# A change to a kernel

A Trainium2 kernel in raw Bass. Each change is traced through the code before it is run; then its result is given, and at the end why.

## The inputs

From the reference program:

~~~python
kernel_name = 'mk_lm_tower_d2_tok_ids768_r4_0ce7c9'
~~~

The reference program's inputs, by name, type and shape:

~~~text
x: int32 [4, 1024]
L0_tok_weight: float32 [192, 50257]
L0_attn_W_qkv: float32 [12, 16, 48]
L0_attn_b_qkv: float32 [12, 48]
L0_attn_W_out: float32 [192, 192]
L0_attn_b_out: float32 [192]
L0_ffn_router_w: float32 [192, 8]
L0_ffn_router_b: float32 [8]
L0_ffn_w1: float32 [8, 192, 512]
L0_ffn_w2: float32 [8, 192, 512]
L0_ffn_w3: float32 [8, 512, 192]
L1_attn_w_qkv: float32 [576, 192]
L1_attn_b_qkv: float32 [576]
L1_attn_w_proj: float32 [192, 192]
L1_attn_b_proj: float32 [192]
L1_attn_projection: float32 [64, 16]
L1_ffn_w_router: float32 [8, 192]
L1_ffn_expert_bias: float32 [8]
L1_ffn_Wg: float32 [8, 384, 192]
L1_ffn_Wu: float32 [8, 384, 192]
L1_ffn_Wd: float32 [8, 192, 384]
L1_ffn_sg: float32 [384, 192]
L1_ffn_su: float32 [384, 192]
L1_ffn_sd: float32 [192, 384]
~~~

## The kernel

This version passes the check below. Parts that the changes do not touch are left out, as marked.

~~~python
# ... lines 1 to 4 stand in the diff
F32 = mybir.dt.float32
BF16 = mybir.dt.bfloat16
I32 = mybir.dt.int32
U32 = mybir.dt.uint32
ALU = mybir.AluOpType
ACT = mybir.ActivationFunctionType
AX = mybir.AxisListType
P = 128
D = 192
DB = D - P
B, S = 4, 1024
T = B * S
NT = T // P
CT = 4
CHUNK = CT * P
TB = S // P
H, HD = 12, 16
GH = 4
NG = H // GH
GD = GH * HD
E = 8
# ... lines 26 to 30 left out
SK = len(Q_STACK) * HD
M_FEAT = 64
KERNEL_EPS = 0.001
F0, F1 = 512, 384
# ... lines 35 to 51 stand in the diff
    def __call__(self, ins):
        self.n += 1
        ins.then_inc(self.sem, 1)
        self.eng.wait_ge(self.sem, START + self.base + self.n)
def sems(new_sem, names):
    return {n: new_sem(n) for n in names.split()}
def layer_norm_stats(nc, dve, link, tiles, stats, mv, var_eps, var_ready):
    dve.nop(nofuse=True)
    for j, tile in enumerate(tiles):
# ... lines 61 to 63 left out
    for j in range(len(tiles)):
# ... lines 65 to 77 left out
def pipeline(eng, turns, start, step, finish):
    start()
    step((0, 0), None, (1, 0))
    with eng.Fori(0, turns - 1) as i:
# ... lines 82 to 84 left out
    finish()
def load_stacks(eng, s, b, g):
    for which, (stack, order) in enumerate(((s.q_stack, Q_STACK), (s.k_stack, K_STACK))):
        for k, part in enumerate(order):
# ... lines 89 to 97 stand in the diff
        ids = sb("ids", [P, NT], I32)
        w_a = sb("w_a", [P, 2, P])
        w_b = sb("w_b", [DB, P])
        wv_a = sb("wv_a", [P, D])
        wv_b = sb("wv_b", [DB + 1, D])
        bias = sb("bias", [P, 3])
# ... lines 104 to 106 left out
        std = sb("std", [P, 2, CT])
        tmp = sb("tmp", [P, 2, CT])
        xn = sb("xn", [P, 2, CT, D])
        xt_a = sb("xt_a", [P, 2, CHUNK])
        xt_b = sb("xt_b", [DB + 1, 2, CHUNK])
# ... lines 112 to 122 stand in the diff
        def _(pool):
            nc.gpsimd.memset(s.ident[:], 0.0).then_inc(m["ep_pool_link"], 1)
            pool.wait_ge(m["ep_pool_link"], START + 1)
            nc.gpsimd.affine_select(out=s.ident[:], in_=s.ident[:], compare_op=ALU.not_equal, fill=1.0, base=0,
                                    pattern=[[-1, P]], channel_multiplier=1).then_inc(m["ep_ident"], 1)
            pool.wait_ge(m["ep_ids"], START + 16)
            GATHERED_AHEAD = 3
            for chunk in range(-GATHERED_AHEAD, NT // CT):
                for t in range((chunk + GATHERED_AHEAD) * CT, min((chunk + GATHERED_AHEAD + 1) * CT, NT)):
                    if t >= TB:
                        pool.wait_ge(gathered[t % TB], 16 * (t // TB))
                    pool.indirect_dma_start(out=h[:, t, :], out_offset=None, in_=a["table"],
                                            in_offset=bass.IndirectOffsetOnAxis(ap=ids[:, t:t + 1], axis=0)
                                            ).then_inc(gathered[t % TB], 16)
                for r in range(3 if chunk >= 0 else 0):
                    k, u = divmod(chunk, 2)
                    pool.wait_ge(two["middle"][u], START + 3 * k + r + 1)
                    nc.gpsimd.tensor_tensor(parts[:, u, r, 2, :], rest[:, u, r, :], parts[:, u, r, 1, :],
                                            ALU.subtract).then_inc(two["low"][u], 1)
        @block.sync
        def _(sp):
            sp.dma_start(ids[:], a["ids"]).then_inc(m["ep_ids"], 16)
# ... lines 145 to 150 stand in the diff
                    cols = slice(u * CHUNK, (u + 1) * CHUNK)
                    for r, (src, which, row) in enumerate(((slice(0, P), 0, 0), (slice(0, P), 1, 0),
                                                           (slice(0, DB), 0, P), (slice(DB, P), 1, P))):
                        n = src.stop - src.start
                        dst = s.qk_parts[which, :, bass.ds(b * D + row, n), cols]
                        sp.dma_start(dst.rearrange("c r t -> r c t"),
                                     parts[src, u, min(r, 2), :, :]).then_inc(two["sent"][u], 16)
            for u in range(2):
                sp.wait_ge(two["sent"][u], START + 4 * 16 * B)
        @block.vector
        def _(dve):
            nc.vector.memset(xt_b[DB:DB + 1, :, :], 1.0).then_inc(m["ep_ones"], 1)
            def tiles_of(u, k):
                return [h[:, k * TB + (u * CT + j), :] for j in range(CT)]
            def chain(u, k):
                return Chain(dve, m["ep_link"], 7, 2 * k + u)
            def statistics(u, k, link):
                for j in range(CT):
                    dve.wait_ge(gathered[u * CT + j], 16 * (k + 1))
                layer_norm_stats(nc, dve, link, tiles_of(u, k), stats[:, u], mv[:, u], var_eps[:, u], two["var"][u])
            def normalise(u, k, link):
                dve.wait_ge(two["std"][u], START + k + 1)
                dve.wait_ge(two["xt_ps"][u], START + k)
                layer_norm_apply(nc, link, tiles_of(u, k), xn[:, u], mv[:, u], var_eps[:, u], std[:, u],
                                 tmp[:, u]).then_inc(two["xn"][u], 1)
# ... lines 176 to 181 left out
                nc.vector.tensor_copy(parts[:, u, r, 1, :], rest[:, u, r, :]).then_inc(two["middle"][u], 1)
# ... lines 183 to 203 left out
        def _(act):
# ... lines 205 to 217 left out
            def step(this, prev, nxt):
                u, k = this
                for r in range(3):
# ... lines 221 to 224 left out
                    nc.scalar.activation(parts[:, u, r, 0, :], ps[:, PS_QK + r, :], ACT.Identity,
                                         bias=bias[:, r:r + 1]).then_inc(two["high"][u], 1)
# ... lines 227 to 236 left out
        def _(pe):
# ... lines 238 to 240 left out
            def transpose(u, k, prev):
                pe.wait_ge(two["xn"][u], START + k + 1)
                if prev:
                    pe.wait_ge(two["xt"][prev[0]], START + 2 * (prev[1] + 1))
# ... lines 245 to 247 left out
                last.then_inc(two["xt_ps"][u], 1)
            def step(this, prev, nxt):
                u, k = this
                pe.wait_ge(two["xt"][u], START + 2 * (k + 1))
                for r in range(3):
                    if prev:
                        pe.wait_ge(two["high"][prev[0]], START + 3 * prev[1] + r + 1)
                    if r < 2:
                        last = nc.tensor.matmul(ps[:, PS_QK + r, :], w_a[:, r, :], xt_a[:, u, :], start=True, stop=True)
                    else:
                        last = nc.tensor.matmul(ps[:, PS_QK + r, :], w_b[:], xt_b[0:DB, u, :], start=True, stop=True)
                    last.then_inc(m["ep_qk_ps"], 1)
                for half in range(2):
                    pe.wait_ge(m["ep_v_left"], START + 2 * (2 * k + u))
                    for j in range(2):
                        toks = slice((2 * half + j) * P, (2 * half + j + 1) * P)
                        dst = ps[:, PS_V + half, j * D:(j + 1) * D]
                        nc.tensor.matmul(dst, xt_a[:, u, toks], wv_a[:], start=True, stop=False)
                        last = nc.tensor.matmul(dst, xt_b[:, u, toks], wv_b[:], start=False, stop=True)
                    last.then_inc(two["v_ps"][u], 1)
# ... lines 268 to 276 stand in the diff
        HALF = 512
        SLOTS = 3
        OUT = 4 + SLOTS
        STEPS = 2 * TB
        W = 32
        IT = HALF // P
        qst, kst, loaded = s.q_stack, s.k_stack, s.loaded
        v_ext = sb("v_ext", [P, NG, TB, GH, W])
        probs = sb("probs", [P, 2, GH, HALF])
        out_t = sb("out_t", [P, 2, HALF])
        half_max = sb("half_max", [P, NG, GH, TB, 2])
        row_max = sb("row_max", [P, NG, GH, TB])
# ... lines 289 to 307 stand in the diff
        UNITS = GH * TB * 2
        AHEAD = 5
        PER = UNITS // STEPS
        before = max_units(0, 0, UNITS) + [("rows", 0, 0), ("rows", 0, 1)] + max_units(1, 0, AHEAD * PER)
        def step_units(g, st, last):
            n1, n2 = g + 1, g + 2
            split, tail = [], []
            if st < STEPS - AHEAD:
                if not (last and n1 >= NG):
                    split = max_units(n1 % NG, (AHEAD + st) * PER, (AHEAD + st + 1) * PER)
            elif not (last and n2 >= NG):
                k = st - (STEPS - AHEAD)
                split = max_units(n2 % NG, k * PER, (k + 1) * PER)
# ... lines 321 to 335 left out
        def turns(eng, body):
            with eng.Fori(0, B - 1) as b:
                body(b, False)
            body(B - 1, True)
        def uses(b, n):
            return (RING0 + n) % SLOTS, RING // SLOTS * b + (RING0 + n) // SLOTS
        def load_max(sp, g, b):
            sp.dma_start(max_dram[g].rearrange("(u k) t -> k u t", u=2), max_rows[:, g, :, :]).then_inc(max_stored[g], 16)
            sp.wait_ge(max_stored[g], START + 16 * (b + 1))
            sp.dma_start(qst[SK:SK + 1, g, :, :].rearrange("o s t -> o (s t)"),
                         max_dram[g].rearrange("(o k) t -> o (k t)", o=1)).then_inc(max_loaded[g], 16)
        @block.sync
# ... lines 348 to 353 stand in the diff
            sp.wait_ge(zeroed, START + 1)
            for x_rows, n in zip(s.x_rows, (blocks_of(1), blocks_of(2))):
                sp.dma_start(x_rows[0:n * P, :].rearrange("(n p) d -> p n d", p=P),
                             zeros[:].unsqueeze(1).to_broadcast([P, n, D])).then_inc(zeros_stored, 16)
            def sequence(b, last):
                for g in range(NG):
                    if not (last and g == NG - 1):
                        n1, b1 = ((g + 1) % NG, b + (g + 1) // NG)
                        for half in range(2):
                            r, k = uses(b, place[last][("rows", n1, half)])
                            sp.wait_ge(ring_free[r], START + k + 1)
                            sp.nop(nofuse=True)
                        load_max(sp, n1, b1)
                    if not last:
                        sp.wait_ge(scores_done[g], START + 2 * STEPS * (b + 1))
                        load_stacks(sp, s, b + 1, g)
            turns(sp, sequence)
            sp.wait_ge(zeros_stored, START + 32)
        @block.gpsimd
        def _(pool):
            nc.gpsimd.memset(v_ext[:], 0.0).then_inc(v_init, 1)
            pool.wait_ge(v_init, START + 1)
            nc.gpsimd.memset(v_ext[:, :, :, :, HD:HD + 1], 1.0).then_inc(v_init, 1)
            pool.wait_ge(v_init, START + 2)
            nc.gpsimd.memset(kst[SK:SK + 1, :, :, :], 1.0).then_inc(ones_row, 1)
            pool.wait_ge(ones_row, START + 1)
            with pool.Fori(0, B) as b:
                for g in range(NG):
                    pool.wait_ge(pv_done[g], START + STEPS * b)
                    src = v_nat[:, bass.ds(b * TB, TB), g * GD:(g + 1) * GD]
# ... lines 384 to 386 left out
        def _(dve):
            def consume(b, n, unit, r, k):
# ... lines 389 to 398 left out
                else:
# ... lines 400 to 403 left out
                    dst = attn[:, bass.ds(b * TB + half * IT, IT), g * GD:(g + 1) * GD]
# ... lines 405 to 433 left out
        def _(act):
            def exps(b, g, st):
# ... lines 436 to 466 left out
        def _(pe):
# ... lines 468 to 517 left out
            def sequence(b, last):
                n = 0
                for g in range(NG):
                    for st in range(STEPS):
# ... lines 522 to 525 left out
                        for what in ORDER:
# ... lines 527 to 532 left out
                            elif left:
                                unit = left.pop(0)
                                ug = unit[1]
                                if unit[2:] == (0, 0, 0):
                                    pe.wait_ge(loaded[ug], START + 16 * LOADS * ((b if ug > g else b + 1) + 1))
                                produce(b, unit, *uses(b, n))
                                n += 1
                        for unit in tail:
                            if unit[0] == "rows":
                                pe.wait_ge(max_done[unit[1]], START + (b + 1 if unit[1] == 0 else b) + 1)
# ... lines 543 to 551 stand in the diff
        router = a[f"w{layer}_router"]
        RB = router.shape[0] - P
        wo_a = sb("wo_a", [P, D])
# ... lines 555 to 557 left out
        rows = sb("rows", [P, 2, CT, D])
        rows_ta = sb("rows_ta", [P, 2, CHUNK])
        rows_tb = sb("rows_tb", [DB + 1, 2, CHUNK])
        x2 = sb("x2", [P, 2, CT, D])
        x2_ta = sb("x2_ta", [P, 2, CHUNK])
        x2_tb = sb("x2_tb", [DB + 1, 2, CHUNK])
        stats = sb("stats", [P, 2, CT, 6])
        mv = sb("mv", [P, 2, CT, 2])
# ... lines 566 to 576 stand in the diff
        def _(sp):
            for dst, src in ((wo_a[:], a[f"w{layer}_out"][0:P, :]), (wo_b[:], a[f"w{layer}_out"][P:D + 1, :]),
# ... lines 579 to 585 stand in the diff
            u, k = chunk
            return bass.ds(k * TB + (u * CT + first), n)
        @block.gpsimd
        def _(pool):
            def take(u, k):
                pool.wait_ge(two["rows_ps"][u], START + k)
                pool.nop(nofuse=True)
                nc.gpsimd.tensor_copy(rows[:, u], attn[:, tiles_of((u, k)), :]).then_inc(two["rows"][u], 1)
                pool.wait_ge(two["rows"][u], START + k + 1)
            def keep(u, k):
                pool.wait_ge(two["x2"][u], START + k + 1)
                pool.nop(nofuse=True)
                nc.gpsimd.tensor_copy(attn[:, tiles_of((u, k)), :], x2[:, u]).then_inc(two["kept"][u], 1)
# ... lines 599 to 605 left out
        def _(dve):
            nc.vector.memset(rows_tb[DB:DB + 1, :, :], 1.0).then_inc(ones, 1)
            nc.vector.memset(x2_tb[DB:DB + 1, :, :], 1.0).then_inc(ones, 1)
            def copy_x2(u, k):
                dve.wait_ge(two["x2_ps"][u], START + k + 1)
                dve.wait_ge(two["logits_ps"][u], START + k)
                nc.vector.tensor_copy(x2_tb[0:DB, u, :], ps[0:DB, PS_XB, :]).then_inc(two["x2_dve"][u], 1)
# ... lines 613 to 617 left out
            def step(this, prev, nxt):
                u, k = this
                link = Chain(dve, chain, 7, 2 * k + u)
                for half in range(2):
                    dve.wait_ge(two["out_ps"][u], START + 2 * k + half + 1)
                    tiles = h[:, tiles_of(this, 2 * half, 2), :]
# ... lines 624 to 628 left out
                tiles = [h[:, k * TB + (u * CT + j), :] for j in range(CT)]
                layer_norm_stats(nc, dve, link, tiles, stats[:, u], mv[:, u], var_eps[:, u], two["var"][u])
# ... lines 631 to 665 left out
        def _(pe):
# ... lines 667 to 673 left out
            def transpose_rows(u, k):
                pe.wait_ge(two["rows"][u], START + k + 1)
                sem, done = two["rows_act"], 2 * k if u == 0 else 2 * (k + 1)
# ... lines 677 to 683 left out
            def project_out(u, k):
                pe.wait_ge(two["rows_act"][u], START + 2 * (k + 1))
                pe.wait_ge(two["added"][1 - u], START + 2 * (k + u))
                for half in range(2):
                    for j in range(2):
                        toks = slice((2 * half + j) * P, (2 * half + j + 1) * P)
                        dst = ps[:, PS_O + half, j * D:(j + 1) * D]
                        nc.tensor.matmul(dst, rows_ta[:, u, toks], wo_a[:], start=True, stop=False)
                        last = nc.tensor.matmul(dst, rows_tb[:, u, toks], wo_b[:], start=False, stop=True)
                    last.then_inc(two["out_ps"][u], 1)
            def compute_logits(u, k):
                pe.wait_ge(two["x2_act"][u], START + k + 1)
                pe.wait_ge(two["x2_dve"][u], START + k + 1)
                pe.wait_ge(*before(two["logits"], u, k))
                for j in range(CT):
                    toks = slice(j * P, (j + 1) * P)
                    dst = ps[:, PS_L, j * E:(j + 1) * E]
                    nc.tensor.matmul(dst, x2_ta[:, u, toks], wr_a[:], start=True, stop=False)
                    last = nc.tensor.matmul(dst, x2_tb[0:RB, u, toks], wr_b[:], start=False, stop=True)
                last.then_inc(two["logits_ps"][u], 1)
# ... lines 704 to 712 left out
                transpose_x2(1, B - 1)
                compute_logits(1, B - 1)
            pipeline(pe, B, lambda: transpose_rows(0, 0), step, finish)
# ... lines 716 to 724 stand in the diff
        BEFORE = LEAD * layer
        ps = s.psum
        before_me = sb("before_me", [P, P])
# ... lines 728 to 732 left out
        bias = sb("bias", [P, E])
        top = sb("top", [P, NT])
        shifted = sb("shifted", [P, NT, E])
        exps = sb("exps", [P, NT, E])
# ... lines 737 to 740 left out
        best_i = sb("best_i", [P, NT, 8], U32)
        best_f = sb("best_f", [P, NT, 8])
        chosen = sb("chosen", [P, k_top, NT, E])
# ... lines 744 to 749 left out
        place = sb("place", [P, KT, E])
        place_f = sb("place_f", [P, KT])
        reached = sb("reached", [P, NBLK, E])
# ... lines 753 to 766 stand in the diff
            nc.gpsimd.iota(block_i[:], [[1, NBLK]], base=0, channel_multiplier=0).then_inc(m["iota"], 1)
            nc.gpsimd.memset(all_ones[:], 1.0).then_inc(m["ones"], 1)
            pool.wait_ge(m["ones"], START + 1)
            nc.gpsimd.affine_select(out=before_me[:], in_=all_ones[:], compare_op=ALU.is_gt, fill=0.0, base=0,
                                    pattern=[[1, P]], channel_multiplier=-1).then_inc(m["ones"], 1)
        @block.tensor
        def _(pe):
            pe.wait_ge(m["ones"], START + 2)
            pe.wait_ge(m["chosen"], START + k_top)
            flat = chosen[:].rearrange("p k t e -> p (k t e)")
            nc.tensor.matmul(ps[:, 0, 0:KT * E], before_me[:], flat, start=True, stop=True)
            nc.tensor.matmul(ps[:, 1, 0:KT * E], all_ones[:], flat, start=True, stop=True).then_inc(m["ranks"], 1)
        @block.scalar
        def _(act):
            act.wait_ge(m["shifted"], START + 1)
            nc.scalar.activation(exps[:], shifted[:], ACT.Exp).then_inc(m["exps"], 1)
        @block.vector
        def _(dve):
            link = Chain(dve, m["chain"])
            def over(x, shape):
# ... lines 787 to 789 left out
            nc.vector.tensor_tensor(shifted[:], s.logits[:], over(top[:].unsqueeze(2), te),
                                    ALU.subtract).then_inc(m["shifted"], 1)
            dve.wait_ge(m["exps"], START + 1)
# ... lines 793 to 827 left out
            dve.wait_ge(m["ones"], START + 2)
# ... lines 829 to 843 left out
            link(nc.vector.tensor_tensor(place[:], place[:], over(start_row[:].unsqueeze(1), kte), ALU.add))
            link(nc.vector.tensor_tensor(place[:], place[:], chosen[:].rearrange("p k t e -> p (k t) e"), ALU.mult))
# ... lines 846 to 850 left out
                link(nc.vector.memset(owner[:], float(E)))
            link(nc.vector.tensor_tensor(reached[:], over(block_f[:].unsqueeze(2), nbe),
                                         over(end_block[:].unsqueeze(1), nbe), ALU.is_ge))
# ... lines 854 to 862 stand in the diff
        FC = F // P
        NE = E + layer
        BEFORE = LEAD * layer
        KT = k_top * NT
        ROUTED = blocks_of(k_top) // 2
# ... lines 868 to 871 left out
        up_a, up_b, down = s.up_a, s.up_b, s.down
        x = sb("x", [P, 2, D])
        xt = sb("xt", [P, 2, 2, P])
        w_b = sb("w_b", [P, 2, F])
        silu = sb("silu", [P, 2, F])
# ... lines 877 to 896 stand in the diff
        def shared_tile(k):
            return 2 * k if k < FIRST else LEAD + 2 * (k - LAST)
        @block.gpsimd
        def _(pool):
            for i in range(KT):
                pool.indirect_dma_start(out=x_rows, out_offset=bass.IndirectOffsetOnAxis(ap=s.place[:, i:i + 1], axis=0),
                                        in_=s.attn[:, i % NT, :], in_offset=None).then_inc(scattered[i % 8], 16)
            def own_weights(k):
                pool.wait_ge(half_done, START + k)
                for u in range(2):
# ... lines 907 to 913 stand in the diff
                pool.wait_ge(scattered[i], 16 * (KT // 8))
            pool.nop(nofuse=True).then_inc(rows_placed, 1)
            with pool.Fori(max(FIRST, 1), LAST) as k:
                own_weights(k)
            if layer == 1:
                pool.wait_ge(stored, START + 16 * ROUTED)
                for c in range(ROUNDS):
                    for p in range(BUFS):
                        if c:
                            pool.wait_ge(summed[p], START + k_top * c)
                        for k in range(k_top):
                            for j in range(PAIR):
                                i = k * NT + (BUFS * c + p) * PAIR + j
                                pool.indirect_dma_start(out=rows[:, p, k, j, :], out_offset=None, in_=y_rows,
                                                        in_offset=bass.IndirectOffsetOnAxis(ap=s.place[:, i:i + 1],
                                                                                            axis=0)
                                                        ).then_inc(landed[p][k * PAIR + j], 16)
        @block.sync
        def _(sp):
            def load(n):
                if n:
                    sp.wait_ge(x_ps, START + FIRST + n)
                sp.dma_start(x[:], x_rows[2 * n * P:(2 * n + 2) * P, :].rearrange("(u p) d -> p u d", p=P)
                             ).then_inc(loaded, 16)
            def store(n):
# ... lines 939 to 944 stand in the diff
            for n in range(ROUTED):
                if n + 2 < ROUTED:
                    load(n + 2)
                store(n)
            sp.wait_ge(stored, START + 16 * ROUTED)
            if layer == 1:
                for i in range(0, NT // PAIR, 2):
                    for p in (i % BUFS, (i + 1) % BUFS):
                        sp.wait_ge(summed[p], START + k_top * (i // BUFS + 1))
                    first, n = i * PAIR, 2 * PAIR
                    sp.dma_start(out[first * P:(first + n) * P, :].rearrange("(t p) d -> p t d", p=P),
                                 s.h[:, first:first + n, :]).then_inc(out_stored, 16)
                sp.wait_ge(out_stored, START + 16 * NT // (2 * PAIR))
        @block.scalar
        def _(act):
            def copy_x(k):
                act.wait_ge(x_ps, START + k + 1)
                act.wait_ge(up_ps, START + 2 * k)
                nc.scalar.copy(xt[:].rearrange("p u v c -> p (u v c)"), ps[:, PS_X, :]).then_inc(xt_done, 1)
            def activate(k, u):
                act.wait_ge(gate_ps, START + 2 * k + u + 1)
                act.wait_ge(g_done, START + 2 * k)
                nc.scalar.activation(silu[:, u, :], ps[:, PS_GATE + u, 0:F], ACT.Silu).then_inc(silu_done, 1)
# ... lines 968 to 978 left out
        def _(dve):
# ... lines 980 to 989 left out
            def take_y(k):
# ... lines 991 to 995 left out
                else:
                    tiles = s.h[:, shared_tile(k):shared_tile(k) + 2, :]
# ... lines 998 to 1004 left out
            def mix(n):
# ... lines 1006 to 1009 left out
                for k in range(k_top):
                    weight = s.gate[:, k, pair].unsqueeze(2).to_broadcast([P, PAIR, D])
                    nc.vector.tensor_tensor(rows[:, p, k], rows[:, p, k], weight, ALU.mult).then_inc(weighted, 1)
                for k in range(k_top):
                    dve.wait_ge(weighted, START + k_top * n + k + 1)
                    dve.wait_ge(summed[p], START + k_top * c + k)
                    nc.vector.tensor_tensor(s.h[:, pair, :], s.h[:, pair, :], rows[:, p, k], ALU.add
                                            ).then_inc(summed[p], 1)
# ... lines 1018 to 1025 left out
            mixed = 0
            for k in range(LAST, PAIRS):
                step(k)
                if k > LAST:
                    for n in range(mixed, mixed + MIXED_IN_TAIL[k - LAST - 1]):
                        mix(n)
                    mixed += MIXED_IN_TAIL[k - LAST - 1]
                take_y(k)
            if layer == 1:
                for n in range(mixed, ROUNDS * BUFS):
# ... lines 1036 to 1042 stand in the diff
                pe.reg_load(next_owner[u], s.owner[0:1, bass.ds(2 * k + u, 1)])
            class Weights:
                def __init__(self, k):
                    self.e = [pe.snap(r, min_val=0, max_val=E - 1) for r in next_owner] if routed(k) else None
                def up(self, u, which):
                    if self.e:
                        return up_a[:, which, bass.ds(self.e[u], 1), :].rearrange("p o f -> p (o f)")
                    return up_a[:, which, NE - 1, :]
                def down(self, u, c):
                    if self.e:
                        return down[:, bass.ds(self.e[u], 1), c, :].rearrange("p o d -> p (o d)")
                    return down[:, NE - 1, c, :]
            def transpose_x(k):
                if routed(k):
                    pe.wait_ge(loaded, START + 16 * (k - FIRST + 1))
                pe.wait_ge(xt_done, START + k)
                for u in range(2):
                    src = x[:, u, :] if routed(k) else s.attn[:, shared_tile(k) + u, :]
# ... lines 1061 to 1064 left out
                last.then_inc(x_ps, 1)
            def half_rows(k):
                pe.wait_ge(xt_done, START + k + 1)
                pe.wait_ge(g_done, START + 2 * k)
# ... lines 1069 to 1087 left out
            def down_project(k, w):
# ... lines 1089 to 1094 left out
                last.then_inc(y_ps, 1)
# ... lines 1096 to 1107 left out
            if layer == 0:
# ... lines 1109 to 1115 left out
                        load_owner(FIRST, u)
                step(k, True)
            with pe.Fori(FIRST, LAST - 1) as k:
# ... lines 1119 to 1127 stand in the diff
        V1 = HD + 1
        HH = H // 2
        PH = 3
# ... lines 1131 to 1134 left out
        NORM = float(HD) ** -0.25
        CHUNKS = NT // CT
        SLOTS = 6
# ... lines 1138 to 1144 left out
        bias = sb("bias", [P, 3])
# ... lines 1146 to 1151 left out
        std = sb("std", [P, 2, CT])
        tmp = sb("tmp", [P, 2, CT])
        xn = sb("xn", [P, 2, CT, D])
        xt = sb("xt", [P, 2, 2, CHUNK])
# ... lines 1156 to 1161 left out
        context = sb("context", [P, 2, PH, HH * V1])
        k_sums = sb("k_sums", [P, PAIRS, HD])
        biased = sb("biased", [P, PAIRS, HD])
# ... lines 1165 to 1177 stand in the diff
        order = sum(front(0), [])
        for c in range(CHUNKS):
            qk_units, v_units = front(c + 1) if c + 1 < CHUNKS else ([], [])
            order += [("kf", c, p) for p in range(PAIRS)]
            if c and c % 2 == 0:
                order.append(("ct", c // 2 - 1, 0))
# ... lines 1184 to 1188 left out
        place = {unit: n for n, unit in enumerate(order)}
        def bank(unit):
            return place[unit] % SLOTS
        def full(unit):
            return ring_full[bank(unit)], START + place[unit] // SLOTS + 1
        def left(unit):
            return ring_free[bank(unit)], START + place[unit] // SLOTS + 1
        @block.sync
        def _(sp):
            wq, wv = a["w1_qk"], a["w1_v"]
            for dst, src in ((w_full[:, 0], wq[0:P, 0]), (w_full[:, 1], wq[DB:D, 1]), (w_full[:, 2], wq[0:P, 2]),
                             (w_half[HIGH, 0], wq[P:D, 0]), (w_half[LOW, 1], wq[0:DB, 1]), (w_half[HIGH, 2], wq[P:D, 2]),
                             (wv_full[:, 0], wv[0:P]), (wv_full[:, 1], wv[DB:D]),
                             (wv_half[HIGH], wv[P:D]), (wv_half[LOW], wv[0:DB]),
# ... lines 1203 to 1208 stand in the diff
            def gather(c):
                u = c % 2
                if 2 <= c < 4:
                    pool.wait_ge(mixed_first, START + c - 1)
                elif c >= 4:
                    pool.wait_ge(mixed, START + c - 3)
                for j in range(CT):
                    t = c * CT + j
                    pool.indirect_dma_start(out=rows[:, u, j, :], out_offset=None, in_=y_rows,
                                            in_offset=bass.IndirectOffsetOnAxis(ap=s.place[:, t:t + 1], axis=0)
                                            ).then_inc(landed[u][j], 16)
            def close_experts(c):
                u = c % 2
                for j in range(CT):
                    pool.wait_ge(landed[u][j], 16 * (c // 2 + 1))
                chunk = slice(c * CT, (c + 1) * CT)
                nc.gpsimd.tensor_copy(rounded[:], rows[:, u]).then_inc(mixing, 1)
                pool.wait_ge(mixing, START + 2 * (c - 2) + 1)
                nc.gpsimd.tensor_tensor(rows[:, u], rounded[:], s.gate[:, 0, chunk].unsqueeze(2).to_broadcast([P, CT, D]),
                                        ALU.mult).then_inc(mixing, 1)
                pool.wait_ge(mixing, START + 2 * (c - 2) + 2)
                nc.gpsimd.tensor_tensor(h[:, chunk, :], h[:, chunk, :], rows[:, u], ALU.add).then_inc(mixed, 1)
            gather(0)
            gather(1)
            nc.gpsimd.memset(context[:], 0.0).then_inc(zeroed, 1)
            nc.gpsimd.memset(ones_v[:], 1.0).then_inc(zeroed, 1)
# ... lines 1235 to 1241 left out
        def _(dve):
# ... lines 1243 to 1253 left out
            def prepare(c):
                u = c % 2
                tiles = [h[:, c * CT + j, :] for j in range(CT)]
# ... lines 1257 to 1293 left out
            def divide(c):
                for i in range(2):
# ... lines 1296 to 1301 left out
                    dst = attn[:, c * CT + 2 * i:c * CT + 2 * i + 2, :].rearrange("p t (h d) -> p t h d", d=HD)
# ... lines 1303 to 1321 left out
        def _(act):
# ... lines 1323 to 1329 left out
            def copy_qk(c):
                for r in range(3):
                    unit = ("qk", c, r)
                    act.wait_ge(*full(unit))
                    nc.scalar.activation(qk[:, c % 2, r, :], ps[:, bank(unit), :], ACT.Identity,
                                         bias=half_bias[:, r:r + 1], scale=NORM).then_inc(ring_free[bank(unit)], 1)
# ... lines 1336 to 1366 left out
        def _(pe):
# ... lines 1368 to 1378 left out
            def project_qk(c):
# ... lines 1380 to 1382 left out
                dst = [ps[:, bank(unit), :] for unit in units]
# ... lines 1384 to 1507 left out
class Stores:
    pass
@contextmanager
# ... lines 1511 to 1524 stand in the diff
            return ctx.enter_context(nc.sbuf_tensor(name, shape, dt))
        def scratch(name, shape, dt=F32):
            return nc.dram_tensor(name, shape, dt, kind="Internal").ap()
        s = Stores()
        s.psum = ctx.enter_context(nc.psum_tensor("psum", [P, 8, 512], F32))
        s.h = sb("h", [P, NT, D])
        s.attn = sb("attn", [P, NT, D])
        s.ident = sb("ident", [P, P])
        s.logits = sb("logits", [P, NT, E])
        s.gate = sb("gate", [P, 2, NT])
        s.place = sb("place", [P, 2 * NT], U32)
        s.owner = sb("owner", [P, blocks_of(2) + NT], I32)
# ... lines 1537 to 1556 stand in the diff
             L1_ffn_Wd, L1_ffn_sg, L1_ffn_su, L1_ffn_sd):
    f = np.float32
    def rows_of(w, n):
        full = np.zeros((n * P, w.shape[-1]), f)
# ... lines 1561 to 1617 left out
~~~

## The check

Each version is built for the chip and then run in the instruction-level simulator with its race detector on. The run must end, and the outputs must be finite and agree with the reference within bounds. A version can fail by a data race, a semaphore race, a deadlock, NaN or inf, wrong values, a read of memory that it has not written, or a refusal by the build. The simulator fills memory that was never written with NaN and refuses most reads of bytes that still belong to an earlier tile.

## Change 1, to the kernel above

~~~diff
--- before.py
+++ after.py
@@ -1,4 +1,4 @@
-from contextlib import ExitStack, contextmanager
+from contextlib import ExitStack, contextmanager, suppress
 import numpy as np
 import concourse.bass as bass
 from concourse import mybir
@@ -35,17 +35,38 @@
 LEAD = NT // 2
 MIXED_IN_TAIL = (1, 1, 2, 2, 2, 2, 1)
 START = 1
-@contextmanager
-def semaphores(nc):
-    taken = []
-    def new_sem(name, start=START):
-        taken.append(nc.alloc_semaphore(name))
+class Semaphores:
+    def __init__(self, nc):
+        self.nc, self.taken, self.to_start = nc, [], []
+    def __call__(self, name, start=START):
+        self.taken.append(self.nc.alloc_semaphore(name))
         if start:
-            nc.sync.sem_inc(taken[-1], start)
-        return taken[-1]
-    yield new_sem
-    nc.clear_and_free_semaphores(taken)
-    nc.all_engine_barrier()
+            self.to_start.append(self.taken[-1])
+        return self.taken[-1]
+    def begin(self, eng):
+        for sem in self.to_start:
+            eng.sem_inc(sem, START)
+    def end(self):
+        self.nc.clear_and_free_semaphores(self.taken)
+class Stages:
+    def __init__(self, nc, *stages):
+        self.nc, self.stages = nc, list(stages)
+        self.sems, self.stage = self.declare()
+        self.sems.begin(nc.sync)
+        nc.all_engine_barrier()
+    def declare(self):
+        if not self.stages:
+            return Semaphores(self.nc), None
+        new_sem = Semaphores(self.nc)
+        stage = self.stages.pop(0)(new_sem)
+        next(stage)
+        return new_sem, stage
+    def run(self):
+        following = self.declare()
+        with suppress(StopIteration):
+            self.stage.send(following[0].begin)
+        self.sems.end()
+        self.sems, self.stage = following
 class Chain:
     def __init__(self, eng, sem, per_turn=0, turn=0):
         self.eng, self.sem, self.base, self.n, self.per_turn = eng, sem, turn * per_turn, 0, per_turn
@@ -89,9 +110,13 @@
             src = s.qk_parts[which, part, bass.ds(b * D + g * GD, GD), :]
             eng.dma_start(stack[k * HD:(k + 1) * HD, g, :, :],
                           src.rearrange("(s r) t -> r s t", r=HD)).then_inc(s.loaded[g], 16)
-def embed_and_project(nc, a, s):
+def embed_and_project(nc, a, s, new_sem):
+    m = sems(new_sem, "ep_ids ep_weights ep_ones ep_ident ep_qk_ps ep_v_left ep_link ep_pool_link ep_rest")
+    two = {n: [new_sem(f"ep_{n}{u}") for u in range(2)] for n in
+           ("var", "std", "xn", "xt_ps", "xt", "v_ps", "high", "middle", "low", "sent")}
+    gathered = [new_sem(f"ep_gathered{t}", start=0) for t in range(TB)]
+    begin_next = yield
     with ExitStack() as ctx:
-        new_sem = ctx.enter_context(semaphores(nc))
         def sb(name, shape, dt=F32):
             return ctx.enter_context(nc.sbuf_tensor("ep_" + name, shape, dt))
         h, v_nat, ps = s.h, s.v_nat, s.psum
@@ -112,11 +137,6 @@
         full = sb("full", [P, 2, 3, CHUNK])
         rest = sb("rest", [P, 2, 3, CHUNK])
         parts = sb("parts", [P, 2, 3, PARTS, CHUNK], BF16)
-        m = sems(new_sem, "ep_ids ep_weights ep_ones ep_ident ep_qk_ps ep_v_left ep_link ep_pool_link ep_rest")
-        two = {n: [new_sem(f"ep_{n}{u}") for u in range(2)] for n in
-               ("var", "std", "xn", "xt_ps", "xt", "v_ps", "high", "middle", "low", "sent")}
-        gathered = [new_sem(f"ep_gathered{t}", start=0) for t in range(TB)]
-        nc.all_engine_barrier()
         block = ctx.enter_context(nc.Block())
         PS_XA, PS_XB, PS_QK, PS_V = 0, 1, 2, 5
         @block.gpsimd
@@ -145,6 +165,7 @@
             for dst, src in ((w_a[:], a["w0_qk_a"]), (w_b[:], a["w0_qk_b"]), (wv_a[:], a["w0_v"][0:P, :]),
                              (wv_b[:], a["w0_v"][P:D + 1, :]), (bias[:], a["b0_qk"])):
                 sp.dma_start(dst, src).then_inc(m["ep_weights"], 16)
+            begin_next(sp)
             with sp.Fori(0, B) as b:
                 for u in range(2):
                     sp.wait_ge(two["low"][u], START + 3 * (b + 1))
@@ -268,9 +289,20 @@
                 if nxt:
                     transpose(*nxt, this)
             pipeline(pe, B, lambda: transpose(0, 0, None), step, lambda: None)
-def softmax_attention(nc, s):
+def softmax_attention(nc, s, new_sem):
+    SLOTS = 3
+    def per_group(name):
+        return [new_sem(f"sa_{name}{g}") for g in range(NG)]
+    max_stored, max_loaded, v_ready = map(per_group, ("max_stored", "max_loaded", "v_ready"))
+    scores_done, exp_done, pv_done, max_done = map(per_group, ("scores_done", "exp_done", "pv_done", "max_done"))
+    ring_full = [new_sem(f"sa_ring_full{r}") for r in range(SLOTS)]
+    ring_free = [new_sem(f"sa_ring_free{r}") for r in range(SLOTS)]
+    out_copied = [new_sem(f"sa_out_copied{r}") for r in range(2)]
+    zeroed, zeros_stored = (new_sem("sa_" + n) for n in ("zeroed", "zeros_stored"))
+    inv_done, v_init, ones_row = (new_sem("sa_" + n)
+                                  for n in ("inv_done", "v_init", "ones_row"))
+    begin_next = yield
     with ExitStack() as ctx:
-        new_sem = ctx.enter_context(semaphores(nc))
         def sb(name, shape, dt=F32):
             return ctx.enter_context(nc.sbuf_tensor("sa_" + name, shape, dt))
         ps, v_nat, attn = s.psum, s.v_nat, s.attn
@@ -289,19 +321,8 @@
         max_rows = sb("max_rows", [HD, NG, 2, P], BF16)
         inv = sb("inv", [P, 2, IT, GH])
         max_dram = nc.dram_tensor("max_rows_dram", [NG, GH * TB, P], BF16, kind="Internal").ap()
-        def per_group(name):
-            return [new_sem(f"sa_{name}{g}") for g in range(NG)]
-        max_stored, max_loaded, v_ready = map(per_group, ("max_stored", "max_loaded", "v_ready"))
-        scores_done, exp_done, pv_done, max_done = map(per_group, ("scores_done", "exp_done", "pv_done", "max_done"))
-        ring_full = [new_sem(f"sa_ring_full{r}") for r in range(SLOTS)]
-        ring_free = [new_sem(f"sa_ring_free{r}") for r in range(SLOTS)]
-        out_copied = [new_sem(f"sa_out_copied{r}") for r in range(2)]
         zeros = sb("zeros", [P, D])
-        zeroed, zeros_stored = (new_sem("sa_" + n) for n in ("zeroed", "zeros_stored"))
-        inv_done, v_init, ones_row = (new_sem("sa_" + n)
-                                      for n in ("inv_done", "v_init", "ones_row"))
         LOADS = 2 * len(Q_STACK)
-        nc.all_engine_barrier()
         block = ctx.enter_context(nc.Block())
         def max_units(g, first, last):
             return [("max", g, k // (2 * TB), k // 2 % TB, k % 2) for k in range(first, last)]
@@ -348,6 +369,7 @@
         def _(sp):
             for g in range(1, NG):
                 load_stacks(sp, s, 0, g)
+            begin_next(sp)
             for n in (UNITS, UNITS + 1):
                 sp.wait_ge(ring_free[n % SLOTS], START + n // SLOTS + 1)
             load_max(sp, 0, 0)
@@ -543,9 +565,13 @@
                             produce(b, unit, *uses(b, n))
                             n += 1
             turns(pe, sequence)
-def close_attention(nc, a, s, layer):
+def close_attention(nc, a, s, layer, new_sem):
+    weights, ones, chain = (new_sem(f"ca{layer}_{n}") for n in ("weights", "ones", "chain"))
+    two = {n: [new_sem(f"ca{layer}_{n}{u}") for u in range(2)] for n in
+           ("rows", "rows_ps", "rows_act", "out_ps", "var", "std", "x2", "x2_ps", "x2_act", "x2_dve",
+            "logits_ps", "logits", "kept", "added")}
+    begin_next = yield
     with ExitStack() as ctx:
-        new_sem = ctx.enter_context(semaphores(nc))
         def sb(name, shape, dt=F32):
             return ctx.enter_context(nc.sbuf_tensor(f"ca{layer}_" + name, shape, dt))
         h, attn, ps = s.h, s.attn, s.psum
@@ -566,11 +592,6 @@
         var_eps = sb("var_eps", [P, 2, CT])
         std = sb("std", [P, 2, CT])
         tmp = sb("tmp", [P, 2, CT])
-        weights, ones, chain = (new_sem(f"ca{layer}_{n}") for n in ("weights", "ones", "chain"))
-        two = {n: [new_sem(f"ca{layer}_{n}{u}") for u in range(2)] for n in
-               ("rows", "rows_ps", "rows_act", "out_ps", "var", "std", "x2", "x2_ps", "x2_act", "x2_dve",
-                "logits_ps", "logits", "kept", "added")}
-        nc.all_engine_barrier()
         block = ctx.enter_context(nc.Block())
         PS_A, PS_B, PS_O, PS_XA, PS_XB, PS_L = 0, 1, 2, 4, 5, 6
         @block.sync
@@ -579,7 +600,8 @@
                              (wr_a[:], router[0:P, :]), (wr_b[:], router[P:, :])):
                 sp.dma_start(dst, src).then_inc(weights, 16)
             for dst, src in s.expert_weights:
-                sp.dma_start(dst, src).then_inc(s.experts_loaded, 16)
+                sp.dma_start(dst, src).then_inc(s.experts_loaded[layer], 16)
+            begin_next(sp)
         def before(sem, u, k):
             return (sem[1], START + k) if u == 0 else (sem[0], START + k + 1)
         def tiles_of(chunk, first=0, n=CT):
@@ -716,9 +738,11 @@
 def blocks_of(k):
     n = k * NT + E - 1
     return n + n % 2
-def route(nc, a, s, layer, k_top):
+def route(nc, a, s, layer, k_top, new_sem):
+    m = {n: new_sem(f"ro{layer}_{n}") for n in
+         ("chain", "ones", "iota", "shifted", "exps", "chosen", "ranks", "bias")}
+    begin_next = yield
     with ExitStack() as ctx:
-        new_sem = ctx.enter_context(semaphores(nc))
         def sb(name, shape, dt=F32):
             return ctx.enter_context(nc.sbuf_tensor(f"ro{layer}_" + name, shape, dt))
         NBLK, KT = blocks_of(k_top), k_top * NT
@@ -753,14 +777,12 @@
         owner = sb("owner", [P, NBLK + 2 * BEFORE])
         picked = sb("picked", [P, NT, E])
         weight_sum = sb("weight_sum", [P, NT])
-        m = {n: new_sem(f"ro{layer}_{n}") for n in
-             ("chain", "ones", "iota", "shifted", "exps", "chosen", "ranks", "bias")}
-        nc.all_engine_barrier()
         block = ctx.enter_context(nc.Block())
         @block.sync
         def _(sp):
             if layer == 1:
                 sp.dma_start(bias[:], a["b1_expert"]).then_inc(m["bias"], 16)
+            begin_next(sp)
         @block.gpsimd
         def _(pool):
             nc.gpsimd.iota(expert_i[:], [[1, E]], base=0, channel_multiplier=0).then_inc(m["iota"], 1)
@@ -854,9 +876,19 @@
             link(nc.vector.tensor_reduce(routed, reached[:], AX.X, ALU.add))
             link(nc.vector.tensor_scalar(routed, routed, float(E - 1), None, ALU.min))
             link(nc.vector.tensor_copy(s.owner[:, 0:NBLK + 2 * BEFORE], owner[:]))
-def experts(nc, a, s, layer, k_top, x_rows, y_rows, out):
+def experts(nc, a, s, layer, k_top, x_rows, y_rows, out, new_sem):
+    (loaded, x_ps, xt_done, half_done, gate_ps, silu_done, up_ps, g_done, g_ps, g_t_done, y_ps, y_done, stored,
+     w_b_done, rows_placed) = (new_sem(f"ex{layer}_{n}") for n in (
+         "loaded", "x_ps", "xt", "half", "gate_ps", "silu", "up_ps", "g", "g_ps", "g_t", "y_ps", "y", "stored",
+         "w_b", "rows_placed"))
+    scattered = [new_sem(f"ex{layer}_scattered{i}", start=0) for i in range(8)]
+    if layer == 1:
+        PAIR, BUFS = 2, 4
+        landed = [[new_sem(f"ex_landed{p}_{i}", start=0) for i in range(k_top * PAIR)] for p in range(BUFS)]
+        weighted, out_stored = (new_sem("ex_" + n) for n in ("weighted", "out_stored"))
+        summed = [new_sem(f"ex_summed{p}") for p in range(BUFS)]
+    begin_next = yield
     with ExitStack() as ctx:
-        new_sem = ctx.enter_context(semaphores(nc))
         def sb(name, shape, dt=F32):
             return ctx.enter_context(nc.sbuf_tensor(f"ex{layer}_" + name, shape, dt))
         F = (F0, F1)[layer]
@@ -877,20 +909,10 @@
         g = sb("g", [P, 2, F])
         g_t = sb("g_t", [P, 2, F])
         y = sb("y", [P, 2, D])
-        (loaded, x_ps, xt_done, half_done, gate_ps, silu_done, up_ps, g_done, g_ps, g_t_done, y_ps, y_done, stored,
-         w_b_done, rows_placed) = (new_sem(f"ex{layer}_{n}") for n in (
-             "loaded", "x_ps", "xt", "half", "gate_ps", "silu", "up_ps", "g", "g_ps", "g_t", "y_ps", "y", "stored",
-             "w_b", "rows_placed"))
-        scattered = [new_sem(f"ex{layer}_scattered{i}", start=0) for i in range(8)]
+        block = ctx.enter_context(nc.Block())
         if layer == 1:
-            PAIR, BUFS = 2, 4
             ROUNDS = NT // (BUFS * PAIR)
             rows = sb("rows", [P, BUFS, k_top, PAIR, D])
-            landed = [[new_sem(f"ex_landed{p}_{i}", start=0) for i in range(k_top * PAIR)] for p in range(BUFS)]
-            weighted, out_stored = (new_sem("ex_" + n) for n in ("weighted", "out_stored"))
-            summed = [new_sem(f"ex_summed{p}") for p in range(BUFS)]
-        nc.all_engine_barrier()
-        block = ctx.enter_context(nc.Block())
         PS_X, PS_GATE, PS_UP, PS_G, PS_Y = 0, 1, 3, 5, 7
         def routed(k):
             return not isinstance(k, int) or FIRST <= k < LAST
@@ -907,7 +929,7 @@
                     e = pool.value_load(s.owner[0:1, bass.ds(2 * k + u, 1)], min_val=0, max_val=E - 1)
                     nc.gpsimd.tensor_copy(w_b[:, u, :], up_b[:, bass.ds(e, 1), :].rearrange("p o f -> p (o f)")
                                           ).then_inc(w_b_done, 1)
-            pool.wait_ge(s.experts_loaded, START + 16 * s.n_expert_loads)
+            pool.wait_ge(s.experts_loaded[layer], START + 16 * s.n_expert_loads)
             if layer == 0:
                 own_weights(0)
             for i in range(8):
@@ -939,6 +961,7 @@
                 sp.wait_ge(y_done, START + FIRST + n + 1)
                 sp.dma_start(y_rows[2 * n * P:(2 * n + 2) * P, :].rearrange("(u p) d -> p u d", p=P), y[:]
                              ).then_inc(stored, 16)
+            begin_next(sp)
             sp.wait_ge(rows_placed, START + 1)
             load(0)
             load(1)
@@ -1036,7 +1059,7 @@
                     mix(n)
         @block.tensor
         def _(pe):
-            pe.wait_ge(s.experts_loaded, START + 16 * s.n_expert_loads)
+            pe.wait_ge(s.experts_loaded[layer], START + 16 * s.n_expert_loads)
             next_owner = [pe.alloc_register(f"ex{layer}_owner{u}") for u in range(2)]
             LOW, HIGH = slice(0, DB), slice(DB, P)
             def load_owner(k, u):
@@ -1119,9 +1142,16 @@
                 step(k, True)
             for k in range(LAST - 1, PAIRS):
                 step(k, k + 1 < PAIRS)
-def relu_attention(nc, a, s, y_rows):
+def relu_attention(nc, a, s, y_rows, new_sem):
+    SLOTS = 6
+    landed = [[new_sem(f"ra_landed{u}_{j}", start=0) for j in range(CT)] for u in range(2)]
+    (weights, halved, zeroed, chain, mixing, mixed, mixed_first, var, ln_std, normed, xt_full, xt_done, accumulated, ctx_copied,
+     context_ready) = (new_sem("ra_" + n) for n in (
+         "weights", "halved", "zeroed", "chain", "mixing", "mixed", "mixed_first", "var", "std", "normed", "xt_full", "xt",
+         "accumulated", "ctx_copied", "context_ready"))
+    ring_full, ring_free = ([new_sem(f"ra_{n}{i}") for i in range(SLOTS)] for n in ("ring_full", "ring_free"))
+    begin_next = yield
     with ExitStack() as ctx:
-        new_sem = ctx.enter_context(semaphores(nc))
         def sb(name, shape, dt=F32):
             return ctx.enter_context(nc.sbuf_tensor("ra_" + name, shape, dt))
         h, attn, ps = s.h, s.attn, s.psum
@@ -1165,13 +1195,6 @@
         inv = sb("inv", [P, 2, 2, H])
         rows = sb("rows", [P, 2, CT, D])
         rounded = sb("rounded", [P, CT, D], BF16)
-        landed = [[new_sem(f"ra_landed{u}_{j}", start=0) for j in range(CT)] for u in range(2)]
-        (weights, halved, zeroed, chain, mixing, mixed, mixed_first, var, ln_std, normed, xt_full, xt_done, accumulated, ctx_copied,
-         context_ready) = (new_sem("ra_" + n) for n in (
-             "weights", "halved", "zeroed", "chain", "mixing", "mixed", "mixed_first", "var", "std", "normed", "xt_full", "xt",
-             "accumulated", "ctx_copied", "context_ready"))
-        ring_full, ring_free = ([new_sem(f"ra_{n}{i}") for i in range(SLOTS)] for n in ("ring_full", "ring_free"))
-        nc.all_engine_barrier()
         block = ctx.enter_context(nc.Block())
         def front(c):
             return [("qk", c, r) for r in range(3)], [("v", c, i) for i in range(2)]
@@ -1203,6 +1226,7 @@
                              (v_bias[:], wv[D:D + 1].to_broadcast([P, D])), (bias[:], a["b1_qk"]),
                              (feat_a[:], a["feat_a"]), (feat_b[:], a["feat_b"])):
                 sp.dma_start(dst, src).then_inc(weights, 16)
+            begin_next(sp)
         WEIGHTS = 14 * 16
         @block.gpsimd
         def _(pool):
@@ -1511,14 +1535,13 @@
 def expert_weights(nc, a, layer):
     up_a, up_b, down = (a[f"e{layer}_{n}"] for n in ("up_a", "up_b", "down"))
     with ExitStack() as ctx:
-        new_sem = ctx.enter_context(semaphores(nc))
         def sb(name, shape):
             return ctx.enter_context(nc.sbuf_tensor(f"w_e{layer}_{name}", shape, F32))
         tiles = sb("up_a", up_a.shape), sb("up_b", [P] + list(up_b.shape[2:])), sb("down", down.shape)
         full, half = tiles[0], tiles[1]
         loads = [(full[:, 0], up_a[:, 0]), (full[0:DB, 1], up_a[DB:P, 1]), (full[DB:P, 1], up_b[:, 1]),
                  (half[DB:P], up_b[:, 0]), (half[0:DB], up_a[0:DB, 1]), (tiles[2][:], down)]
-        yield tiles, loads, new_sem(f"experts{layer}_loaded")
+        yield tiles, loads
 def tower(nc, a, out):
     with ExitStack() as ctx:
         def sb(name, shape, dt=F32):
@@ -1537,20 +1560,31 @@
         s.qk_parts = scratch("qk_parts", [2, PARTS, B * D, S], BF16)
         s.x_rows = [scratch(f"x_rows{i}", [blocks_of(i + 1) * P, D]) for i in range(2)]
         y_rows = [scratch(f"y_rows{i}", [blocks_of(i + 1) * P, D]) for i in range(2)]
-        with (semaphores(nc) as new_sem, nc.sbuf_tensor("v_nat", [P, NT, D], F32) as s.v_nat,
+        lasting = Semaphores(nc)
+        s.loaded = [lasting(f"stacks_loaded{g}") for g in range(NG)]
+        s.experts_loaded = [lasting(f"experts{layer}_loaded") for layer in range(2)]
+        lasting.begin(nc.sync)
+        def block_of(layer, k_top):
+            return (lambda new_sem: close_attention(nc, a, s, layer, new_sem),
+                    lambda new_sem: route(nc, a, s, layer, k_top, new_sem),
+                    lambda new_sem: experts(nc, a, s, layer, k_top, s.x_rows[layer], y_rows[layer], out, new_sem))
+        stages = Stages(nc, lambda new_sem: embed_and_project(nc, a, s, new_sem),
+                        lambda new_sem: softmax_attention(nc, s, new_sem), *block_of(0, 1),
+                        lambda new_sem: relu_attention(nc, a, s, y_rows[0], new_sem), *block_of(1, 2))
+        with (nc.sbuf_tensor("v_nat", [P, NT, D], F32) as s.v_nat,
               nc.sbuf_tensor("q_stack", [SK + 1, NG, GH, S], BF16) as s.q_stack,
               nc.sbuf_tensor("k_stack", [SK + 1, NG, GH, S], BF16) as s.k_stack):
-            s.loaded = [new_sem(f"stacks_loaded{g}") for g in range(NG)]
-            embed_and_project(nc, a, s)
-            softmax_attention(nc, s)
-        for layer, k_top in enumerate((1, 2)):
+            stages.run()
+            stages.run()
+        for layer in range(2):
             if layer == 1:
-                relu_attention(nc, a, s, y_rows[0])
-            with expert_weights(nc, a, layer) as ((s.up_a, s.up_b, s.down), s.expert_weights, s.experts_loaded):
+                stages.run()
+            with expert_weights(nc, a, layer) as ((s.up_a, s.up_b, s.down), s.expert_weights):
                 s.n_expert_loads = len(s.expert_weights)
-                close_attention(nc, a, s, layer)
-                route(nc, a, s, layer, k_top)
-                experts(nc, a, s, layer, k_top, s.x_rows[layer], y_rows[layer], out)
+                for _ in range(3):
+                    stages.run()
+        lasting.end()
+        nc.all_engine_barrier()
 def _layouts(x, L0_tok_weight, L0_attn_W_qkv, L0_attn_b_qkv, L0_attn_W_out, L0_attn_b_out, L0_ffn_router_w,
              L0_ffn_router_b, L0_ffn_w1, L0_ffn_w2, L0_ffn_w3, L1_attn_w_qkv, L1_attn_b_qkv, L1_attn_w_proj,
              L1_attn_b_proj, L1_attn_projection, L1_ffn_w_router, L1_ffn_expert_bias, L1_ffn_Wg, L1_ffn_Wu,
~~~

### Trace

1. Hunks in order.
 - The import gains `suppress`.
 - `semaphores(nc)` becomes `Semaphores` (`begin` adds START, `end` clears and frees) and `Stages` (declares the next stage, runs the current one, ends it).
 - `embed_and_project`, `softmax_attention`, `close_attention`, `route`, `experts` and `relu_attention` become generators. Names are allocated first, then `begin_next = yield`, then the body; `nc.all_engine_barrier()` before each `nc.Block()` is gone.
 - Each sync program gains `begin_next(sp)`.
 - `experts_loaded` becomes a two-entry list.
 - In `experts`, `rows` is allocated after the Block is entered.
 - `expert_weights` loses its semaphore.
 - `tower` allocates `lasting`, builds `Stages` and calls `stages.run()` for each stage.

2. Python flow. `declare` pops a lambda, calls it and runs `next(stage)` up to the yield, so the names exist. `self.stage.send(following[0].begin)` resumes the body, which ends in StopIteration, and that is suppressed. Stages listed: 2, then 3 for layer 0, then 1, then 3, which is 9. Runs made: 2 + 3 + 1 + 3 = 9. On the last run `declare` returns an empty `Semaphores` and None, and `begin_next` loops over nothing. The counts match.

3. Names read before the yield. `softmax_attention` needs `SLOTS` and NG, and it now sets `SLOTS = 3` first. `relu_attention` sets `SLOTS = 6` first. `experts` uses `k_top * PAIR` after `PAIR, BUFS = 2, 4`; `ROUNDS` stays in the body. The stages read `s.v_nat`, `s.up_a` and `s.expert_weights` only after `send`, inside their `with`. No name is missing.

4. Start values of the first stage. `lasting.begin(nc.sync)` and `self.sems.begin(nc.sync)` both precede `nc.all_engine_barrier()` in `Stages.__init__`. `gathered` has start=0 and stays out of `to_start`. Its waits use 16 * (k + 1) without START, which agrees.

5. Lasting counts. Each layer's loads add 16 * 6 = 96 to `s.experts_loaded[layer]`, and the waits ask for START + 96 on the same entry. `s.loaded[g]` keeps START plus its loads. Both are cleared only at `lasting.end()`, after the last stage.

6. Start values of later stages. Stage n+1 is incremented by sync inside stage n's Block. Could an engine enter block n+1 before that? The old code cleared a stage's semaphores straight after the Block's exit, with nothing printed between, so the exit must already join the engines for that clear to be sound. Given that join, START of stage n+1 is in place before any wait of stage n+1, and what compute leaves in SBUF or PSUM for the next stage is ordered by the same join, while the stack and expert loads have their own waits on `s.loaded` and `s.experts_loaded`.

7. Number of names.
 - ep: 9 + 20 + 8 = 37.
 - sa: 21 + 3 + 3 + 2 + 2 + 3 = 34.
 - ca: 3 + 28 = 31 each.
 - ro: 8 each.
 - ex0: 15 + 8 = 23.
 - ra: 8 + 15 + 12 = 35.
 - ex1: 15 + 8 + 16 + 2 + 4 = 45.
 - lasting: 3 + 2 = 5.
 The largest live set is 37 + 34 + 5 = 76. The sum of all is 257, while the Trainium skill's overview gives 256 semaphores per NeuronCore, so cleared numbers have to be used again.

8. Clear against the next increment of a reused number. `run` for ep ends with `self.nc.clear_and_free_semaphores(self.taken)`, now with no barrier behind it. `run` for sa first calls `declare`, which allocates ca0's 31 numbers from a pool that now holds ep's 37. The sa Block then begins. Its sync program issues `load_stacks(sp, s, 0, g)` for g = 1, 2 and then `begin_next(sp)`, which adds 1 to ca0's semaphores.
 Does anything put the clear before those increments? The deleted `nc.all_engine_barrier()` of the old `semaphores` stood exactly there, and the one before the Block is deleted too. The Block's exit join lies before the clear, not after it. If the clear is queued on sync, program order closes the question. If it is on another engine, nothing printed orders it against `eng.sem_inc(sem, START)` on sync. The engine that `clear_and_free_semaphores` uses and the allocator's choice are not printed.

9. One of the tightest instances is the route stage. `run` for ro0 declares ex0 just after ca0's numbers were freed. In layer 0 the sync program of `route` skips the bias load, so its first act is `begin_next(sp)`: 15 increments for ex0 with no wait before them. A clear of ca0's 31 numbers elsewhere would run alongside. Landing second, it would set `loaded`, `x_ps` and the rest back to 0, and `wait_ge(rows_placed, START + 1)` would never be met. Landing first, the values are right. The overview page of the Trainium skill says the engines run in parallel and synchronise only through semaphores, so the position of the clear in the text gives no order against sync.

10. Does a later wait repair it? ex0's first waits come after ro0's exit join, so both the clear and the increment precede them. The order between clear and increment stays open, and so does the value a wait meets. For `start=0` semaphores such as `scattered`, the first increment comes in the stage itself, after the join, and is safe.

11. `rows` allocated inside the Block in `experts`. ExitStack frees it before the Block's exit, and nothing is allocated between, so no other tensor takes its bytes while the stage is running. This one closes.

12. `begin_next(sp)` and its neighbours on sync. In ep it stands after the weight DMAs, in ex before `rows_placed`, in ca after the expert loads. It contains no wait, so it adds no cycle.

13. Weighing. Memory hazards, counts and Python flow close. The riskiest change is the missing barrier between the clear of stage n-1 and sync's START increments for stage n+1, which may share numbers. The printed lines order it only if the clear sits on sync or the allocator avoids fresh numbers. The old code's barrier at that point suggests the clear is on another engine. The forecast is a semaphore race, reported before any hang from a lost START; a pass remains possible.

Verdict before the run: it fails with a semaphore race (chance of passing: 42 in 100).

### Result

The version failed with a semaphore race.

~~~text
SemaphoreRace: SP (I-1118) increments semaphore 105:ca0_weights from 0 to 1 but is not ordered after Pool (I-1090), which cleared it: on hardware the increment may land before that and be discarded.
~~~

## Trying a fix

Step 8 found this fault: I-1090 is Pool's clear of the numbers that `embed_and_project` freed, 105 among them, and I-1118 is SP's START increment of `ca0_weights` on number 105. SP must wait for Pool's clear; one shared count covers step 9 and all stages.

~~~diff
--- before.py
+++ after.py
@@ -64,7 +64,12 @@
     def run(self):
         following = self.declare()
+        def begin_next(eng):
+            eng.wait_ge(self.cleared, START + self.ended)
+            following[0].begin(eng)
         with suppress(StopIteration):
-            self.stage.send(following[0].begin)
+            self.stage.send(begin_next)
         self.sems.end()
+        self.nc.gpsimd.sem_inc(self.cleared, 1)
+        self.ended += 1
         self.sems, self.stage = following
 class Chain:
@@ -1564,4 +1569,5 @@
         s.loaded = [lasting(f"stacks_loaded{g}") for g in range(NG)]
         s.experts_loaded = [lasting(f"experts{layer}_loaded") for layer in range(2)]
+        cleared = lasting("stages_cleared")
         lasting.begin(nc.sync)
         def block_of(layer, k_top):
@@ -1572,4 +1578,5 @@
                         lambda new_sem: softmax_attention(nc, s, new_sem), *block_of(0, 1),
                         lambda new_sem: relu_attention(nc, a, s, y_rows[0], new_sem), *block_of(1, 2))
+        stages.cleared, stages.ended = cleared, 0
         with (nc.sbuf_tensor("v_nat", [P, NT, D], F32) as s.v_nat,
               nc.sbuf_tensor("q_stack", [SK + 1, NG, GH, S], BF16) as s.q_stack,
~~~

Pool raises `cleared` after each clear in its own program order, and SP waits for START plus the number of ended stages before it adds any START. Pool's increment stands before it enters the next Block, so no cycle forms. One more lasting semaphore makes the largest printed live set 77. The remaining risk is a second race hidden by the first, where the deleted barriers also ordered something else. Chance of passing: 84 in 100.

The patched version passed the check.

The pass confirms the missing order of Pool's clear before SP's increments (not run on a chip). The patch cures it. SP now also waits in the last stage, where `to_start` is empty. Issuing the increments from Pool's programs should also order them, by Pool's program order; that was not run.

"Before it adds any START" is too wide: `lasting` and the first stage get theirs without that wait. "After each clear" is too: none follows `lasting.end()`.

## Why change 1 failed

The rule comes from the message: an increment of a reused number must be ordered after its clear. The overview page of the Trainium skill adds that engines synchronise only through semaphores. Before the change, the barrier in `semaphores` ordered the same clear.

A chip could be harmed: the increment may be discarded, and a lost START leaves a wait such as `wait_ge(rows_placed, START + 1)` unmet (not run).

The trace in hindsight. The forecast was right, and by the real cause. Step 8 decided it. Step 7's counts hold when recounted: 37, 34, 31, 8, 23, 35, 45, with 76 live and 257 in all. The patched version adds one lasting semaphore.

Step 13 is false in "the allocator avoids fresh numbers": fresh numbers are the safe ones, and it would have to avoid the freed ones.

Step 7 showed that some numbers must be reused. Step 8 left open which engine clears and whether the next stage gets the numbers just freed. The result settles both: Pool clears, and `ca0_weights` got a cleared number. Step 6 rests on an inferred Block exit join. The patched version relies on the same join for the clear to follow the stage's last waits, while its new semaphore orders the clear before the increments. Step 9's instance was not reported.

To carry over. When semaphore setup for a later stage moves into a running Block and barriers go, check for each reused number that a join, a barrier or a semaphore wait lies between the clear on one engine and the first increment on another.
